# Causal and window mask for the local-attention scores written into PSUM by ScalarE instead of by an identity matmul on TensorE

A Trainium2 kernel in raw Bass, reviewed for correctness before it was run.

## The reference

~~~python
import numpy as np
import jax
import jax.numpy as jnp
def _softmax(x, axis=-1):
    return jax.nn.softmax(x, axis=axis)
def _gelu(x):
    return jax.nn.gelu(x, approximate=True)
def _silu(x):
    return jax.nn.silu(x)
def _sigmoid(x):
    return jax.nn.sigmoid(x)
def _layernorm(x, axis=-1, eps=1e-05):
    m = jnp.mean(x, axis=axis, keepdims=True)
    v = jnp.var(x, axis=axis, keepdims=True)
    return (x - m) / jnp.sqrt(v + eps)
def _scatter_add(tgt, idx, src, axis=0):
    return tgt.at[idx].add(src)
def _segment_sum(src, seg, n):
    return jax.ops.segment_sum(src, seg, n)
kernel_name = 'mk_seq_postln_d1_jaxref_r4_6d01df'
def setup_inputs(seed: int=0):
    np.random.seed(seed)
    _w = jnp.asarray
    def _L0_attn_setup():
        import jax, jax.numpy as jnp
        import numpy as np
        N_HEADS = 16
        key = jax.random.key(seed)
        ks = jax.random.split(key, 9)
        B, S, E = (2, 512, 256)
        s = 1.0 / np.sqrt(E)
        return {'x': jax.random.normal(ks[0], (B, S, E), jnp.float32), 'Wq': jax.random.normal(ks[1], (E, E), jnp.float32) * s, 'bq': jax.random.normal(ks[2], (E,), jnp.float32) * 0.01, 'Wk': jax.random.normal(ks[3], (E, E), jnp.float32) * s, 'bk': jax.random.normal(ks[4], (E,), jnp.float32) * 0.01, 'Wv': jax.random.normal(ks[5], (E, E), jnp.float32) * s, 'bv': jax.random.normal(ks[6], (E,), jnp.float32) * 0.01, 'Wo': jax.random.normal(ks[7], (E, E), jnp.float32) * s, 'bo': jax.random.normal(ks[8], (E,), jnp.float32) * 0.01}
    _L0_attn_in = _L0_attn_setup()
    def _L0_ffn_setup():
        import jax, jax.numpy as jnp
        import numpy as np
        DIM = 256
        DEPTH = 2
        HEADS = 8
        DIM_HEAD = 64
        WINDOW = 128
        INNER = HEADS * DIM_HEAD
        HID = int(DIM * 4 * 2 / 3)
        B, N = (2, 2048)
        QK_SCALE = 8.0
        def shift_token(t):
            t1, t2 = jnp.split(t, 2, axis=-1)
            t2 = jnp.pad(t2, ((0, 0), (1, 0), (0, 0)))[:, :-1]
            return jnp.concatenate([t1, t2], axis=-1)
        def l2norm(t):
            return t / jnp.clip(jnp.linalg.norm(t, axis=-1, keepdims=True), 1e-12)
        def rotate_half(x):
            x1, x2 = jnp.split(x, 2, axis=-1)
            return jnp.concatenate([-x2, x1], axis=-1)
        def rotary_xpos(q, k):
            n = q.shape[-2]
            half_idx = jnp.arange(0, DIM_HEAD, 2, dtype=jnp.float32)
            inv_freq = 1.0 / 10000.0 ** (half_idx / DIM_HEAD)
            t = jnp.arange(n, dtype=jnp.float32)
            freqs = t[:, None] * inv_freq[None, :]
            freqs = jnp.concatenate([freqs, freqs], axis=-1)
            base = (half_idx + 0.4 * DIM_HEAD) / (1.4 * DIM_HEAD)
            power = (t - n // 2) / float(WINDOW // 2)
            scale = base[None, :] ** power[:, None]
            scale = jnp.concatenate([scale, scale], axis=-1)
            cos, sin = (jnp.cos(freqs), jnp.sin(freqs))
            q = q * cos * scale + rotate_half(q) * sin * scale
            k = k * cos / scale + rotate_half(k) * sin / scale
            return (q, k)
        def local_attention(q, k, v):
            b, h, n, d = q.shape
            w = n // WINDOW
            bq = q.reshape(b, h, w, WINDOW, d) * QK_SCALE
            bk = k.reshape(b, h, w, WINDOW, d)
            bv = v.reshape(b, h, w, WINDOW, d)
            def look_around(t):
                p = jnp.pad(t, ((0, 0), (0, 0), (1, 0), (0, 0), (0, 0)))
                return jnp.concatenate([p[:, :, :w], p[:, :, 1:]], axis=3)
            bk, bv = (look_around(bk), look_around(bv))
            bt = jnp.arange(n).reshape(w, WINDOW)
            btp = jnp.pad(bt, ((1, 0), (0, 0)), constant_values=-1)
            btk = jnp.concatenate([btp[:w], btp[1:]], axis=1)
            sim = jnp.einsum('bhwid,bhwjd->bhwij', bq, bk)
            i = bt[:, :, None]
            j = btk[:, None, :]
            mask = (i < j) | (i > j + WINDOW) | (j == -1)
            sim = jnp.where(mask, -jnp.finfo(sim.dtype).max, sim)
            attn = jax.nn.softmax(sim, axis=-1)
            out = jnp.einsum('bhwij,bhwjd->bhwid', attn, bv)
            return out.reshape(b, h, n, d)
        def _layer(x, wqkv, qs, ksc, wo, lg, lb, w1, b1, w2, b2):
            b, n, _ = x.shape
            h = shift_token(x)
            qkv = h @ wqkv
            q, k, v = jnp.split(qkv, 3, axis=-1)
            to_heads = lambda t: t.reshape(b, n, HEADS, DIM_HEAD).transpose(0, 2, 1, 3)
            q, k, v = (to_heads(q), to_heads(k), to_heads(v))
            q = l2norm(q) * qs
            k = l2norm(k) * ksc
            q, k = rotary_xpos(q, k)
            o = local_attention(q, k, v)
            o = o.transpose(0, 2, 1, 3).reshape(b, n, INNER)
            x = x + o @ wo
            h = shift_token(x)
            mu = h.mean(-1, keepdims=True)
            var = h.var(-1, keepdims=True)
            h = (h - mu) / jnp.sqrt(var + 1e-05) * lg + lb
            h = h @ w1 + b1
            a, g = jnp.split(h, 2, axis=-1)
            h = a * jax.nn.gelu(g, approximate=False)
            x = x + h @ w2 + b2
            return x
        key = jax.random.key(seed)
        ks = jax.random.split(key, 6)
        return {'x': jax.random.normal(ks[0], (B, N, DIM), jnp.float32), 'wqkv': jax.random.normal(ks[1], (DEPTH, DIM, 3 * INNER), jnp.float32) * 0.02, 'q_scale': jnp.ones((DEPTH, DIM_HEAD), jnp.float32), 'k_scale': jnp.ones((DEPTH, DIM_HEAD), jnp.float32), 'wo': jax.random.normal(ks[2], (DEPTH, INNER, DIM), jnp.float32) * 0.02, 'ln_g': jnp.ones((DEPTH, DIM), jnp.float32), 'ln_b': jnp.zeros((DEPTH, DIM), jnp.float32), 'w1': jax.random.normal(ks[3], (DEPTH, DIM, 2 * HID), jnp.float32) * 0.02, 'b1': jnp.zeros((DEPTH, 2 * HID), jnp.float32), 'w2': jax.random.normal(ks[4], (DEPTH, HID, DIM), jnp.float32) * 0.02, 'b2': jnp.zeros((DEPTH, DIM), jnp.float32)}
    _L0_ffn_in = _L0_ffn_setup()
    _d = {'L0_attn_x': _L0_attn_in['x'], 'L0_attn_Wq': _L0_attn_in['Wq'], 'L0_attn_bq': _L0_attn_in['bq'], 'L0_attn_Wk': _L0_attn_in['Wk'], 'L0_attn_bk': _L0_attn_in['bk'], 'L0_attn_Wv': _L0_attn_in['Wv'], 'L0_attn_bv': _L0_attn_in['bv'], 'L0_attn_Wo': _L0_attn_in['Wo'], 'L0_attn_bo': _L0_attn_in['bo'], 'L0_ffn_wqkv': _L0_ffn_in['wqkv'], 'L0_ffn_q_scale': _L0_ffn_in['q_scale'], 'L0_ffn_k_scale': _L0_ffn_in['k_scale'], 'L0_ffn_wo': _L0_ffn_in['wo'], 'L0_ffn_ln_g': _L0_ffn_in['ln_g'], 'L0_ffn_ln_b': _L0_ffn_in['ln_b'], 'L0_ffn_w1': _L0_ffn_in['w1'], 'L0_ffn_b1': _L0_ffn_in['b1'], 'L0_ffn_w2': _L0_ffn_in['w2'], 'L0_ffn_b2': _L0_ffn_in['b2']}
    _x0 = _d['L0_attn_x']
    _d['L0_attn_x'] = jax.random.normal(jax.random.fold_in(jax.random.key(seed), 1), (16, 512, 256), dtype=_x0.dtype)
    del _x0
    return _d
def reference(L0_attn_x, L0_attn_Wq, L0_attn_bq, L0_attn_Wk, L0_attn_bk, L0_attn_Wv, L0_attn_bv, L0_attn_Wo, L0_attn_bo, L0_ffn_wqkv, L0_ffn_q_scale, L0_ffn_k_scale, L0_ffn_wo, L0_ffn_ln_g, L0_ffn_ln_b, L0_ffn_w1, L0_ffn_b1, L0_ffn_w2, L0_ffn_b2):
    def _L0_attn_ref(x, Wq, bq, Wk, bk, Wv, bv, Wo, bo):
        import jax, jax.numpy as jnp
        import numpy as np
        N_HEADS = 16
        B, S, E = x.shape
        H = N_HEADS
        D = E // H
        q = (x @ Wq.T + bq).reshape(B, S, H, D)
        k = (x @ Wk.T + bk).reshape(B, S, H, D)
        v = (x @ Wv.T + bv).reshape(B, S, H, D)
        scores = jnp.einsum('bqnd,bknd->bnqk', q, k) / jnp.sqrt(jnp.float32(D))
        attn = jax.nn.softmax(scores, axis=1)
        out = jnp.einsum('bnqk,bknd->bnqd', attn, v)
        out = out.transpose(0, 2, 1, 3).reshape(B, S, E)
        return out @ Wo.T + bo
    def _L0_ffn_ref(x, wqkv, q_scale, k_scale, wo, ln_g, ln_b, w1, b1, w2, b2):
        import jax, jax.numpy as jnp
        import numpy as np
        DIM = 256
        DEPTH = 2
        HEADS = 8
        DIM_HEAD = 64
        WINDOW = 128
        INNER = HEADS * DIM_HEAD
        HID = int(DIM * 4 * 2 / 3)
        B, N = (2, 2048)
        QK_SCALE = 8.0
        def shift_token(t):
            t1, t2 = jnp.split(t, 2, axis=-1)
            t2 = jnp.pad(t2, ((0, 0), (1, 0), (0, 0)))[:, :-1]
            return jnp.concatenate([t1, t2], axis=-1)
        def l2norm(t):
            return t / jnp.clip(jnp.linalg.norm(t, axis=-1, keepdims=True), 1e-12)
        def rotate_half(x):
            x1, x2 = jnp.split(x, 2, axis=-1)
            return jnp.concatenate([-x2, x1], axis=-1)
        def rotary_xpos(q, k):
            n = q.shape[-2]
            half_idx = jnp.arange(0, DIM_HEAD, 2, dtype=jnp.float32)
            inv_freq = 1.0 / 10000.0 ** (half_idx / DIM_HEAD)
            t = jnp.arange(n, dtype=jnp.float32)
            freqs = t[:, None] * inv_freq[None, :]
            freqs = jnp.concatenate([freqs, freqs], axis=-1)
            base = (half_idx + 0.4 * DIM_HEAD) / (1.4 * DIM_HEAD)
            power = (t - n // 2) / float(WINDOW // 2)
            scale = base[None, :] ** power[:, None]
            scale = jnp.concatenate([scale, scale], axis=-1)
            cos, sin = (jnp.cos(freqs), jnp.sin(freqs))
            q = q * cos * scale + rotate_half(q) * sin * scale
            k = k * cos / scale + rotate_half(k) * sin / scale
            return (q, k)
        def local_attention(q, k, v):
            b, h, n, d = q.shape
            w = n // WINDOW
            bq = q.reshape(b, h, w, WINDOW, d) * QK_SCALE
            bk = k.reshape(b, h, w, WINDOW, d)
            bv = v.reshape(b, h, w, WINDOW, d)
            def look_around(t):
                p = jnp.pad(t, ((0, 0), (0, 0), (1, 0), (0, 0), (0, 0)))
                return jnp.concatenate([p[:, :, :w], p[:, :, 1:]], axis=3)
            bk, bv = (look_around(bk), look_around(bv))
            bt = jnp.arange(n).reshape(w, WINDOW)
            btp = jnp.pad(bt, ((1, 0), (0, 0)), constant_values=-1)
            btk = jnp.concatenate([btp[:w], btp[1:]], axis=1)
            sim = jnp.einsum('bhwid,bhwjd->bhwij', bq, bk)
            i = bt[:, :, None]
            j = btk[:, None, :]
            mask = (i < j) | (i > j + WINDOW) | (j == -1)
            sim = jnp.where(mask, -jnp.finfo(sim.dtype).max, sim)
            attn = jax.nn.softmax(sim, axis=-1)
            out = jnp.einsum('bhwij,bhwjd->bhwid', attn, bv)
            return out.reshape(b, h, n, d)
        def _layer(x, wqkv, qs, ksc, wo, lg, lb, w1, b1, w2, b2):
            b, n, _ = x.shape
            h = shift_token(x)
            qkv = h @ wqkv
            q, k, v = jnp.split(qkv, 3, axis=-1)
            to_heads = lambda t: t.reshape(b, n, HEADS, DIM_HEAD).transpose(0, 2, 1, 3)
            q, k, v = (to_heads(q), to_heads(k), to_heads(v))
            q = l2norm(q) * qs
            k = l2norm(k) * ksc
            q, k = rotary_xpos(q, k)
            o = local_attention(q, k, v)
            o = o.transpose(0, 2, 1, 3).reshape(b, n, INNER)
            x = x + o @ wo
            h = shift_token(x)
            mu = h.mean(-1, keepdims=True)
            var = h.var(-1, keepdims=True)
            h = (h - mu) / jnp.sqrt(var + 1e-05) * lg + lb
            h = h @ w1 + b1
            a, g = jnp.split(h, 2, axis=-1)
            h = a * jax.nn.gelu(g, approximate=False)
            x = x + h @ w2 + b2
            return x
        for l in range(DEPTH):
            x = _layer(x, wqkv[l], q_scale[l], k_scale[l], wo[l], ln_g[l], ln_b[l], w1[l], b1[l], w2[l], b2[l])
        return x
    x = L0_attn_x
    x = _layernorm(x + _L0_attn_ref(x, L0_attn_Wq, L0_attn_bq, L0_attn_Wk, L0_attn_bk, L0_attn_Wv, L0_attn_bv, L0_attn_Wo, L0_attn_bo), axis=-1)
    x = _layernorm(x + _L0_ffn_ref(x, L0_ffn_wqkv, L0_ffn_q_scale, L0_ffn_k_scale, L0_ffn_wo, L0_ffn_ln_g, L0_ffn_ln_b, L0_ffn_w1, L0_ffn_b1, L0_ffn_w2, L0_ffn_b2), axis=-1)
    return x
_drawn_inputs = setup_inputs
def setup_inputs(seed=0):
    import zlib
    import numpy as np
    out = dict(_drawn_inputs(seed))
    spreads = {'L0_ffn_q_scale': (1.0, 0.6),
     'L0_ffn_k_scale': (1.0, 0.6),
     'L0_ffn_ln_g': (1.0, 0.6),
     'L0_ffn_ln_b': (0.0, 0.8),
     'L0_ffn_b1': (0.0, 0.8),
     'L0_ffn_b2': (0.0, 0.1)}
    factors = {'L0_attn_bq': 6.222, 'L0_attn_bk': 7.406, 'L0_attn_bo': 8.0}
    for name, (base, spread) in spreads.items():
        noise = np.random.default_rng([zlib.crc32(name.encode()), seed]).standard_normal(out[name].shape)
        drawn = base * np.exp(spread * noise) if base else spread * noise
        out[name] = jnp.asarray(drawn.astype(out[name].dtype))
    for name, factor in factors.items():
        out[name] = (out[name] * factor).astype(out[name].dtype)
    return out
~~~

## The kernel before

This version passed the check below.

Parts that the change does not touch are left out, as marked.

~~~python
from contextlib import ExitStack
import numpy as np
import concourse.bass as bass
from concourse import mybir
F32 = mybir.dt.float32
F32R = mybir.dt.float32r
BF16 = mybir.dt.bfloat16
ACT = mybir.ActivationFunctionType
ALU = mybir.AluOpType
AX = mybir.AxisListType
P = 128
SEQS, SEQ, CH = 16, 512, 256
TILES = SEQ // P
CT = CH // P
HEADS, HDIM = 16, 16
JH = HEADS // CT
UNITS = TILES * TILES
EPS = 1e-5
TERMS = [(0, 0), (0, 1), (1, 0), (1, 1), (0, 2), (2, 0), (1, 2), (2, 1)]
def need(engine, sem, value):
    if not (isinstance(value, int) and value <= 0):
        engine.wait_ge(sem, value)
# ... lines 23 to 28 left out
def head_attention(nc, ctx, x_in, w, x_out, consts, W0=None, raw=None):
    ident, identr, half = consts["ident"], consts["identr"], consts["minus_half"]
    ones_row, minus_identb = consts["ones_row"], consts["minus_identb"]
    def sb(name, shape, dtype=F32):
        return ctx.enter_context(nc.sbuf_tensor("a_" + name, shape, dtype))
    def sem(name):
        return ctx.enter_context(nc.semaphore("a_" + name))
    def bank(name, shape=(P, 512)):
        return ctx.enter_context(nc.psum_tensor("a_" + name, list(shape), F32))
# ... lines 38 to 48 left out
    NE = 4
# ... lines 50 to 58 left out
    S = bank("S", (P, HEADS, P))
    O = bank("O", (P, CT + 1, P))
    ZI = O[:, CT]
    YZ = bank("YZ", (P, 2, CH))
    Y = YZ[:, 0]
    Z = YZ[:, 1, :P]
    B = [bank("B0"), bank("B1")]
# ... lines 66 to 97 left out
    PACKED = 16 * 2 * len(TERMS)
    T_AT, V_AT, V_OUT_AT = 0, (12, 13, 14, 14), (14, 15)
    QK_AT = ((1, 2), (4, 5), (6, 8), (9, 10))
    READY_AT = tuple(at[1] for at in QK_AT)
    PARTS = 3
    DVE_HEADS = 11
    PACK_AT = tuple(u + 2 for u in READY_AT)
    X_AT = 2
    LAST_LAG = 9
# ... lines 107 to 125 left out
    ORDER = part_count_order()
    LESS = [(i, part) for u in range(UNITS) for i, part in less_at_of(READY_AT, u)]
# ... lines 128 to 130 left out
    def _(sp):
# ... lines 132 to 149 left out
        sp.dma_start(bv_rows[:], w["bv"].partition_broadcast(P)).then_inc(s_w, 16)
        sp.dma_start(bo_row[:], w["bo"].unsqueeze(0)).then_inc(s_w, 16)
        load_x(0)
        sp.wait_ge(s_bo, 5)
# ... lines 154 to 183 left out
    def _(pool):
        def sum_heads(n, u):
            U = UNITS * n + u
# ... lines 187 to 218 left out
    def _(act):
        def evacuate_xT(n):
            for ct in range(CT):
                act.wait_ge(s_pt, 8 * n + ct + 1)
                nc.scalar.activation(xT[:, ct], B[ct][:], ACT.Copy).then_inc(s_xT, 1)
        def part_of_qk(n, i, part):
            which, ot = divmod(i, CT)
# ... lines 226 to 241 left out
        def one(n, par, r):
            for u in units_of(n):
                if exists(n):
                    U = UNITS * n + u
                    need(act, s_av, U - NE + 1)
                    for b in range(4):
                        hs = slice(4 * b, 4 * b + 4)
                        act.wait_ge(s_sub, 4 * U + b + 1)
                        nc.scalar.activation(probs[u % NE][:, hs], S[:, hs], ACT.Exp, scale=HDIM ** -0.5).then_inc(s_exp, 1)
                parts_now = parts_at(u) if exists(n) and exists(n + 1) else []
                if exists(n) and exists(n + 1) and u == T_AT + 1:
# ... lines 253 to 256 left out
                if uu % TILES == TILES - 1 and exists(nn):
                    qt = uu // TILES
                    act.wait_ge(s_av, UNITS * nn + uu + 1)
                    need(act, s_Y, TILES * nn + qt - 1)
                    nc.scalar.activation(oT[qt % 2][:], O[:, 0:CT], ACT.Copy).then_inc(s_oT, 1)
                for i, part in parts_now[-1:]:
                    part_of_qk(n + 1, i, part)
# ... lines 264 to 268 left out
    def _(dve):
# ... lines 270 to 290 left out
        def one(n, par, r):
            for u in units_of(n):
                if exists(n):
                    U = UNITS * n + u
                    dve.wait_ge(s_S, U + 1)
                    need(dve, s_sub, 4 * U - 4)
                    nc.vector.tensor_reduce(out=negmax[u % 2][:], in_=S[:].rearrange("p h q -> p q h"),
                                            axis=AX.X, op=ALU.max, negate=True).then_inc(s_nm, 1)
                nn, back, uu = lagged(n, u, 3, UNITS)
                nr, _, ur = lagged(n, u, 5, UNITS)
                residual_now = ur % TILES == TILES - 1 and exists(nr)
                if exists(nn):
                    U = UNITS * nn + uu
# ... lines 304 to 350 left out
    def _(pe):
# ... lines 352 to 374 left out
        def less_part(n, i, part):
            which, ot = divmod(i, CT)
            pe.wait_ge(s_part, part_count(n, i, part))
            nc.tensor.matmul(B[ot][:], minus_identb[:], parts[which][:, part, ot], start=False, stop=True,
                             skip_group_check=True).then_inc(s_less, 1)
        def project_v(n, tile, k):
            j, t = divmod(tile, 2)
# ... lines 382 to 396 left out
        def scores_bank(n, par, r, u, b):
            U = UNITS * n + u
# ... lines 399 to 410 left out
        def less_max(U, u):
            pe.wait_ge(s_nm, U + 1)
            for b in range(4):
                nc.tensor.matmul(S[:, 4 * b:4 * b + 4], identr[:],
                                 negmax[u % 2][:].unsqueeze(1).to_broadcast([P, 4, P]),
                                 start=False, stop=True, skip_group_check=True).then_inc(s_sub, 1)
        def times_v(nn, uu, pn, part):
            qt, kt = uu // TILES, uu % TILES
# ... lines 419 to 435 left out
        def sum_z(nn, uu):
            U = UNITS * nn + uu
# ... lines 438 to 500 left out
def make_constants(nc, ctx):
    def sb(name, shape, dtype=F32):
        return ctx.enter_context(nc.sbuf_tensor("c_" + name, shape, dtype))
# ... lines 504 to 506 left out
    s_i = ctx.enter_context(nc.semaphore("c_identity"))
    with nc.Block() as block:
        @block.gpsimd
        def _(pool):
            nc.gpsimd.memset(c["minus_half"][:], -0.5).then_inc(s_i, 1)
            nc.gpsimd.memset(c["ones_row"][:], 1.0).then_inc(s_i, 1)
            nc.gpsimd.memset(c["ident"][:], 0.0).then_inc(s_i, 1)
            pool.wait_ge(s_i, 3)
            nc.gpsimd.affine_select(out=c["ident"][:], in_=c["ident"][:], compare_op=ALU.not_equal, fill=1.0, base=0,
                                    pattern=[[-1, P]], channel_multiplier=1).then_inc(s_i, 1)
        @block.vector
        def _(dve):
            dve.wait_ge(s_i, 4)
            nc.vector.tensor_copy(c["identr"][:], c["ident"][:]).then_inc(s_i, 1)
            nc.vector.tensor_copy(c["identb"][:], c["ident"][:]).then_inc(s_i, 1)
            nc.vector.tensor_scalar(c["minus_identb"][:], c["ident"][:], -1.0, None, ALU.mult).then_inc(s_i, 1)
            dve.wait_ge(s_i, 7)
    return c
LAYERS = 2
LHEADS, LDIM = 8, 64
INNER = LHEADS * LDIM
HID = int(CH * 4 * 2 / 3)
CHUNKS = -(-HID // P)
HC = -(-HID // CHUNKS)
LAST = HID - (CHUNKS - 1) * HC
ALL_SEQS = LAYERS * SEQS
ALL_TILES = ALL_SEQS * TILES
MASKED = -1e30
PAIRS = INNER // P
IH = INNER // P
def layer_of(n):
    return n // SEQS
def load_layer(nc, ctx, tag):
    def sb(name, shape, dtype=F32):
        return ctx.enter_context(nc.sbuf_tensor(f"w{tag}_" + name, shape, dtype))
    return {"o": sb("o", [P, IH, CH]), "w2": sb("w2", [P, CHUNKS, CH]),
            "b1": sb("b1", [P, 2, CHUNKS]), "ln_g": sb("g", [P, CT]), "ln_b": sb("b", [P, CT])}
LAYER_LOADS = 7
SPLITS = [("wqkv", 0), ("w1", 0), ("wqkv", 1), ("w1", 1)]
# ... lines 546 to 560 left out
def layers(nc, ctx, x_a, x_b, y_out, w, W, raw, consts):
    ident, half, identb = consts["ident"], consts["minus_half"], consts["identb"]
    def sb(name, shape, dtype=F32):
        return ctx.enter_context(nc.sbuf_tensor("b_" + name, shape, dtype))
    def sem(name):
        return ctx.enter_context(nc.semaphore("b_" + name))
    def bank(name, shape=(P, 512)):
        return ctx.enter_context(nc.psum_tensor("b_" + name, list(shape), F32))
# ... lines 569 to 572 left out
    srow = [sb(f"srow{i}", [P, 4, LDIM]) for i in range(LAYERS)]
    mask = [sb(f"mask{i}", [P, 2, P], BF16) for i in range(2)]
    zero_col = sb("zero_col", [P, 1])
    carrier = sb("carrier", [P, 1])
    HIGH, LOW = 0, 1
# ... lines 578 to 591 left out
    nb = [sb(f"nb{i}", [P, 4]) for i in range(2)]
    probs = [sb(f"p{i}", [P, 4, 2 * P]) for i in range(2)]
    rs = [sb(f"rs{i}", [P, LHEADS]) for i in range(2)]
    rinv = sb("rinv", [P, LHEADS])
    PT = [sb(f"PT{i}", [P, 4, 2 * P]) for i in range(2)]
# ... lines 597 to 611 left out
    X = [bank(f"X{i}") for i in range(3)]
    SB = bank("S", (P, 4, 2 * P))
    M = bank("M")
    F = [bank(f"F{i}", (P, 2, 2 * P)) for i in range(2)]
# ... lines 616 to 620 left out
    s_hT = sem("hT")
    s_hTe = sem("hT_evacuated")
    s_hTl = sem("hT_low")
    s_hnl = sem("hnT_low")
    s_raw = sem("raw_weights")
    s_high, s_split = sem("weights_high"), sem("weights_split")
    s_q, s_k, s_v = sem("q"), sem("k"), sem("v")
    s_sq = sem("squares")
    s_ve = sem("v_evacuated")
    s_rot = sem("rot_products")
    s_ss = sem("sums_of_squares")
    s_qr = sem("q_rotated")
    s_ks = sem("k_sum")
    s_rn = sem("norms")
    s_kr = sem("k_rotated")
    s_qkT = sem("qkT")
    s_qkTe = sem("qkT_evacuated")
    s_qkTl = sem("qkT_low")
    s_S = sem("scores")
    s_mx = sem("row_max")
    s_nb = sem("exp_bias")
    s_pr = sem("probs")
    s_PT = sem("probs_transposed")
    s_PTe = sem("PT_evacuated")
    s_AV = sem("av")
    s_ri = sem("row_sums_inverted")
    s_on = sem("o_normalised")
    s_oT = sem("oT")
    s_oTe = sem("oT_evacuated")
    s_wo = sem("o_projected")
    s_x2 = sem("x2")
    s_sh = [sem(f"shifted{i}") for i in range(TILES)]
    s_st = sem("ln_stats")
    s_rs = sem("ln_rstd")
    s_lsh = sem("ln_shift")
    s_hn = sem("ln_normed")
    s_F = sem("F")
# ... lines 658 to 667 left out
    WEIGHTS = 16 * (LAYER_LOADS + 1 + 8)
    block = ctx.enter_context(nc.Block())
    def split_weights(j):
        dst, cols = (wqkv, 3 * INNER) if SPLITS[j][0] == "wqkv" else (w1, 2 * HID)
        return raw[:, :, 0:cols], dst[:, HIGH], dst[:, LOW]
    def split_at(n, w_):
        return {(0, 2): 1, (SEQS - 1, 2): 2, (SEQS, 3): 3}.get((n, w_)) if isinstance(n, int) else None
    def output_half(n, w_):
        h, d = (1, 2) if w_ < 2 else (0, 1)
# ... lines 677 to 679 left out
    def gated(engine, unit, n, w_, t):
        h, _, m = output_half(n, w_)
        if not seq_exists(m):
            return
        cols = slice(t * P, (t + 1) * P)
        engine.wait_ge(s_ge, 2 * m + h + 1)
        engine.wait_ge(s_Fa, 3 * (TILES * m + 2 * h + 2))
        unit.tensor_tensor(a_sb[h][0:HC, 0:CHUNKS - 1, cols], a_sb[h][0:HC, 0:CHUNKS - 1, cols],
                           g_sb[h][0:HC, 0:CHUNKS - 1, cols], ALU.mult)
        unit.tensor_tensor(a_sb[h][0:LAST, CHUNKS - 1, cols], a_sb[h][0:LAST, CHUNKS - 1, cols],
                           g_sb[h][0:LAST, CHUNKS - 1, cols], ALU.mult).then_inc(s_um[t], 1)
    def tile_exists(t):
        return not isinstance(t, int) or 0 <= t < ALL_TILES
    def seq_exists(n):
        return not isinstance(n, int) or 0 <= n < ALL_SEQS
    def sequences(engine, one):
        def peeled(n):
            one(n, n % 2, n // 2, lambda d: (n + d) // SEQS)
        for n in range(4):
            peeled(n)
        for layer, first, end in ((0, 4, SEQS - 2), (1, SEQS + 2, 2 * SEQS - 2)):
            with engine.Fori(0, (end - first) // 2) as i:
                for j in range(2):
                    one(2 * i + (first + j), j, i + first // 2, lambda d: layer)
            for n in range(end, end + 4):
                peeled(n)
    def back(n, w, lag):
        return (n, w - lag) if w >= lag else (n - 1, w - lag + TILES)
    @block.sync
    def _(sp):
        def load_x(n, par, r, layer):
            src = x_a if layer == 0 else x_b
            s = n - layer * SEQS
            sp.dma_start(x_tok[par][:], src[bass.ts(s, 1), :, :].rearrange("a (t p) c -> p (a t) c", p=P)
                         ).then_inc(s_x[par], 16)
        start_layer_loads(sp, W[1], w, 1, s_w)
        sp.dma_start(base_tab[:], w["tab"].rearrange("(t p) k d -> p t k d", p=P)).then_inc(s_w, 16)
        H = LDIM // 2
        for layer in range(LAYERS):
            for i, name in enumerate(("q_scale", "k_scale")):
                row = w[name][layer]
                sp.dma_start(srow[layer][:, 2 * i], row.partition_broadcast(P)).then_inc(s_w, 16)
                swapped = w[name + "_swapped"][layer]
                sp.dma_start(srow[layer][:, 2 * i + 1], swapped.partition_broadcast(P)).then_inc(s_w, 16)
        load_x(0, 0, 0, 0)
        def one(n, par, r, layer):
            for w_ in range(TILES):
                T = TILES * n + w_
                j = {(0, 0): 1, (0, 3): 2, (SEQS - 1, 3): 3}.get((n, w_)) if isinstance(n, int) else None
                if j is not None:
                    sp.wait_ge(s_split, j)
                    load_raw(sp, raw, w, j, s_raw)
# ... lines 732 to 740 left out
                if w_ % 2 == 0:
                    h, d, m = finished_half(n, w_)
                    if seq_exists(m):
# ... lines 744 to 749 left out
                        sp.dma_start(dst[bass.ts(s, 1), h * 2 * P:(h + 1) * 2 * P, :].rearrange("a (t p) c -> p (a t) c", p=P),
                                     src[:]).then_inc(s_stored[h], 16)
                if w_ == (2 if isinstance(n, int) and n == SEQS + 1 else 1) and seq_exists(n + 1) and seq_exists(n):
                    need(sp, s_x2, TILES * n)
                    if isinstance(n, int) and SEQS <= n + 1 <= SEQS + 2:
                        for h in range(2):
                            sp.wait_ge(s_stored[h], 16 * (n - SEQS + 2 if n + 1 < SEQS + 2 else SEQS))
                    load_x(n + 1, 1 - par, None, layer(1))
                if w_ % 2 == 1:
                    h, d, m = output_half(n, w_)
                    if seq_exists(m) and layer(-d) == LAYERS - 1:
                        sp.wait_ge(s_stored[h], 16 * m)
                        sp.dma_start(x0[h][:], x_a[bass.ts(m - SEQS, 1), h * 2 * P:(h + 1) * 2 * P, :]
                                     .rearrange("a (t p) c -> p (a t) c", p=P)).then_inc(s_x0[h], 16)
                if isinstance(n, int) and n == ALL_SEQS + 1 and w_ == 2:
                    break
        sequences(sp, one)
# ... lines 767 to 769 left out
    def _(pool):
# ... lines 771 to 780 left out
        for i in range(2):
            nc.gpsimd.memset(hT1[i][:].bitcast(F32), 0.0).then_inc(s_c, 1)
            nc.gpsimd.memset(a_sb[i][:], 1.0).then_inc(s_c, 1)
            nc.gpsimd.memset(mask[i][:], 0.0).then_inc(s_c, 1)
        nc.gpsimd.memset(hs[:], 0.0).then_inc(s_c, 1)
        pool.wait_ge(s_c, 8)
        for i in range(2):
            nc.gpsimd.affine_select(out=mask[i][:, i], in_=mask[i][:, i], compare_op=ALU.is_ge, fill=MASKED, base=0,
                                    pattern=[[-1, P]], channel_multiplier=1).then_inc(s_c, 1)
            nc.gpsimd.affine_select(out=mask[i][:, 1 - i], in_=mask[i][:, 1 - i], compare_op=ALU.is_ge, fill=MASKED,
                                    base=0, pattern=[[1, P]], channel_multiplier=-1).then_inc(s_c, 1)
        rotate(0)
        norms(0, 0)
        def one(n, par, r, layer):
            for w_ in range(TILES):
                T = TILES * n + w_
# ... lines 797 to 817 left out
                if w_ % 2 == 0:
                    gated(pool, nc.gpsimd, n, w_, 1)
                if isinstance(n, int) and n == ALL_SEQS + 1 and w_ == 2:
                    break
        sequences(pool, one)
    @block.scalar
    def _(act):
        def evacuate_hT(T, n, w_, layer):
            act.wait_ge(s_hT, T + 2)
            if tile_exists(T + 1):
                p = (w_ + 1) % 2
                nc.scalar.activation(hT0[p][:, HIGH], X[2][:, 0:P], ACT.Copy)
                nc.scalar.activation(hT1[p][:, HIGH, 1:P + 1], X[2][:, P:2 * P], ACT.Copy)
                last_col = zero_col[:] if (w_ + 1) % TILES == TILES - 1 else X[2][:, 2 * P - 1:2 * P]
                last = nc.scalar.activation(hT1[1 - p][:, HIGH, 0:1], last_col, ACT.Copy)
            if tile_exists(T - 2):
                n2, w2_ = back(n, w_, 2)
# ... lines 835 to 853 left out
        def evacuate_v(t, w_):
            act.wait_ge(s_v, t + 1)
            need(act, s_AV, t - 2)
            nc.scalar.activation(v[:, w_], X[2][:], ACT.Copy).then_inc(s_ve, 1)
        def gate(T, i, w_, layer):
            c = 3 * (w_ % 2) + i
# ... lines 860 to 863 left out
        def split_high(j):
# ... lines 865 to 869 left out
            src, high, _ = split_weights(j)
            nc.scalar.activation(high, src, ACT.Copy).then_inc(s_high, 1)
        split_high(0)
        act.wait_ge(s_w, WEIGHTS)
# ... lines 874 to 877 left out
        def one(n, par, r, layer):
            for w_ in range(TILES):
                T = TILES * n + w_
# ... lines 881 to 884 left out
                if live:
                    act.wait_ge(s_qkT, 2 * T + 1)
                    nc.scalar.activation(qT[:, HIGH], X[0][:].rearrange("p (b q) -> p b q", q=P), ACT.Copy).then_inc(s_qkTe, 1)
                    act.wait_ge(s_qkT, 2 * T + 2)
                    nc.scalar.activation(kT[:, HIGH, :, p], X[1][:].rearrange("p (b q) -> p b q", q=P), ACT.Copy
                                         ).then_inc(s_qkTe, 1)
                if feed:
                    gate(T, 0, w_, layer)
                if tile_exists(T + 1) or tile_exists(T - 2):
                    evacuate_hT(T, n, w_, layer)
                if tile_exists(T - 1):
                    act.wait_ge(s_oT, T)
                    nc.scalar.activation(oT[:], M[:], ACT.Copy).then_inc(s_oTe, 1)
                if live:
                    exps(T, w_, 0)
                if tile_exists(T + 1):
                    squares(T + 1)
                if live:
                    act.wait_ge(s_PT, 2 * T + 1)
                    evacuate_PT(w_, 0)
                if w_ % 2 == 0:
                    h, d = (1, 2) if w_ == 0 else (0, 1)
                    m = n - d
                    if seq_exists(m):
                        act.wait_ge(s_Fg, 3 * (TILES * m + 2 * h + 2))
                        nc.scalar.activation(g_sb[h][0:HC, 0:CHUNKS - 1], g_sb[h][0:HC, 0:CHUNKS - 1], ACT.Gelu)
                        nc.scalar.activation(g_sb[h][0:LAST, CHUNKS - 1], g_sb[h][0:LAST, CHUNKS - 1], ACT.Gelu
                                             ).then_inc(s_ge, 1)
                if feed:
                    gate(T, 1, w_, layer)
                if live:
                    exps(T, w_, 1)
                if tile_exists(T + 1):
                    evacuate_v(T + 1, (w_ + 1) % TILES)
                if feed:
                    gate(T, 2, w_, layer)
                if live:
                    act.wait_ge(s_PT, 2 * T + 2)
                    evacuate_PT(w_, 1)
                if split_at(n, w_) is not None:
                    split_high(split_at(n, w_))
                if isinstance(n, int) and n == ALL_SEQS + 1 and w_ == 2:
                    break
        def keys(w_):
            return slice(0, P) if w_ == 0 else slice(0, 2 * P)
        def exps(T, w_, hf):
            act.wait_ge(s_nb, 2 * T + hf + 1)
            for e in range(2):
                for ps in range(2):
                    i, h = 2 * e + ps, 4 * hf + 2 * ps + e
                    last = nc.scalar.activation(probs[hf][:, i, keys(w_)], SB[:, i, keys(w_)], ACT.Exp,
                                                bias=nb[hf][:, i:i + 1], scale=rn[w_ % 2][:, h:h + 1],
                                                accum_out=rs[w_ % 2][:, h:h + 1])
            last.then_inc(s_pr, 1)
        def evacuate_PT(w_, hf):
            nc.scalar.activation(PT[hf][:, :, keys(w_)], SB[:, :, keys(w_)], ACT.Copy).then_inc(s_PTe, 1)
        sequences(act, one)
    @block.vector
    def _(dve):
        def rot_products(t, w_, layer):
            for i in range(2):
                dve.wait_ge(s_sq, 2 * t + i + 1)
                need(dve, s_qkT, 2 * t - 1 + i)
                src = X[i][:].rearrange("p (h d) -> p h d", d=LDIM)
                rows = tab[layer][:, w_]
                cos = rows[:, 2 * i].unsqueeze(1).to_broadcast([P, LHEADS, LDIM])
                sin = rows[:, 2 * i + 1].unsqueeze(1).to_broadcast([P, LHEADS, LDIM])
                H = LDIM // 2
                nc.vector.tensor_tensor(t1[i][:], src, cos, ALU.mult)
                nc.vector.tensor_tensor(t2[i][:, :, 0:H], src[:, :, H:LDIM], sin[:, :, 0:H], ALU.mult)
                nc.vector.tensor_tensor(t2[i][:, :, H:LDIM], src[:, :, 0:H], sin[:, :, H:LDIM], ALU.mult
                                        ).then_inc(s_rot, 1)
            nc.vector.tensor_reduce(out=ss[:].rearrange("p (a h) -> p a h", a=2), in_=sq[:], axis=AX.X, op=ALU.add
# ... lines 958 to 961 left out
        def scale_k(t, p):
            dve.wait_ge(s_rn, t + 1)
            nc.vector.tensor_tensor(t1[1][:], t1[1][:], rn[p][:, LHEADS:2 * LHEADS].unsqueeze(2)
                                    .to_broadcast([P, LHEADS, LDIM]), ALU.mult).then_inc(s_kr, 1)
        def low_qkT(T, i, p):
            dst, high = ((qT[:, LOW], qT[:, HIGH]), (kT[:, LOW, :, p], kT[:, HIGH, :, p]))[i]
            dve.wait_ge(s_qkTe, 2 * T + i + 1)
            nc.vector.tensor_tensor(dst, X[i][:].rearrange("p (b q) -> p b q", q=P), high, ALU.subtract
                                    ).then_inc(s_qkTl, 1)
        def row_max(T, w_, hf):
            cols = slice(0, P) if w_ == 0 else slice(0, 2 * P)
            dve.wait_ge(s_S, 2 * T + hf + 1)
            nc.vector.tensor_reduce(out=mx[:], in_=SB[:, :, cols], axis=AX.X, op=ALU.max).then_inc(s_mx, 1)
            dve.wait_ge(s_mx, 2 * T + hf + 1)
            nc.vector.scalar_tensor_tensor(
                out=nb[hf][:].rearrange("p (e s) -> p e s", e=2), in0=mx[:].rearrange("p (e s) -> p e s", e=2),
                scalar=-1.0, in1=rn[w_ % 2][:, 4 * hf:4 * hf + 4].rearrange("p (s e) -> p e s", e=2),
                op0=ALU.mult, op1=ALU.mult).then_inc(s_nb, 1)
        def value(T, i, w_, layer):
# ... lines 981 to 1008 left out
        def one(n, par, r, layer):
            for w_ in range(TILES):
                T = TILES * n + w_
# ... lines 1012 to 1024 left out
                if tile_exists(T - 1):
# ... lines 1026 to 1028 left out
                    nc.vector.tensor_tensor(o_n[:].rearrange("p (h d) -> p h d", d=LDIM),
                                            M[:].rearrange("p (h d) -> p h d", d=LDIM),
                                            rinv[:].unsqueeze(2).to_broadcast([P, LHEADS, LDIM]), ALU.mult
                                            ).then_inc(s_on, 1)
                if tile_exists(T + 1):
# ... lines 1034 to 1071 left out
                if seq_exists(m):
                    t, pm = w_ % 2, par if d == 2 else 1 - par
                    dve.wait_ge(s_w2, 4 * m + 2 * h + t + 1)
                    if t == 0 and not (isinstance(m, int) and m == 0):
                        dve.wait_ge(s_stored[h], 16 * m)
                    nc.vector.tensor_tensor(xo[h][:, t], F[1][:, t], x2[pm][:, 2 * h + t], ALU.add).then_inc(s_xo, 1)
                if split_at(n, w_) is not None:
                    split_low(split_at(n, w_))
                if isinstance(n, int) and n == ALL_SEQS + 1 and w_ == 2:
                    break
        def finished(n, w_, layer):
# ... lines 1083 to 1105 left out
        sequences(dve, one)
    @block.tensor
    def _(pe):
        PART_PAIRS = [(HIGH, HIGH), (HIGH, LOW), (LOW, HIGH)]
        def keys(w_):
            return slice(0, P) if w_ == 0 else slice(0, 2 * P)
        def transpose_h(T, n, w_, par):
            need(pe, s_ve, min(T + 1, ALL_TILES) if isinstance(T, int) else T + 1)
            if not (isinstance(T, int) and T < 0):
                pe.wait_ge(s_hTe, T + 1)
            if tile_exists(T + 1):
# ... lines 1117 to 1120 left out
                for ct in range(CT):
                    last = nc.tensor.transpose(X[2][:, ct * P:(ct + 1) * P], x_tok[pn][:, wn, ct * P:(ct + 1) * P], ident[:])
            if tile_exists(T - 2):
                pe.wait_ge(s_hn, T - 1)
                for ct in range(CT):
                    last = nc.tensor.transpose(X[2][:, (2 + ct) * P:(3 + ct) * P], hn[:, ct * P:(ct + 1) * P], ident[:])
            last.then_inc(s_hT, 1)
        counts = {}
        def x_count(n, pn):
            return 16 * (n // 2 + 1) if isinstance(n, int) else counts["next"]
        def projection_ready(t, layer):
            pe.wait_ge(s_hTl, t + 1)
            if isinstance(t, int) and t % (TILES * SEQS) == 0:
                pe.wait_ge(s_split, SPLITS.index(("wqkv", layer)) + 1)
            need(pe, s_qkTl, 2 * t)
        def project(i, signal):
            for k in range(CT):
                for a, b in PART_PAIRS:
                    last = nc.tensor.matmul(X[i][:], hT_of(k, a), wqkv[:, b, k, i * INNER:(i + 1) * INNER],
                                            start=(k == 0 and (a, b) == PART_PAIRS[0]),
                                            stop=(k == CT - 1 and (a, b) == PART_PAIRS[-1]))
            last.then_inc(signal, 1)
        tile_parity = {}
        def hT_of(k, part):
            p = tile_parity["next"]
            return hT0[p][:, part] if k == 0 else hT1[p][:, part, 0:P]
        def scores(T, w_, hf):
            need(pe, s_PTe, 2 * T + hf)
            cols = keys(w_)
            m = mask[w_ % 2][:].rearrange("p a q -> p (a q)")[:, cols]
            for e in range(2):
                nc.tensor.matmul(SB[:, 2 * e:2 * e + 2, cols], identb[:],
                                 m.unsqueeze(1).to_broadcast([P, 2, cols.stop]), start=True, stop=False,
                                 skip_group_check=True)
            if hf == 0:
                pe.wait_ge(s_qkTl, 2 * T + 2)
            for ps in range(2):
                for e in range(2):
                    rows = slice(64 * e, 64 * e + 64)
                    for a, b in PART_PAIRS:
                        last = nc.tensor.matmul(SB[:, 2 * e + ps, cols], qT[rows, a, 2 * hf + ps],
                                                kT[rows, b, 2 * hf + ps].rearrange("p a q -> p (a q)")[:, cols],
                                                start=False, stop=True, skip_group_check=True)
            last.then_inc(s_S, 1)
        def transpose_probs(T, w_, hf):
            pe.wait_ge(s_pr, 2 * T + hf + 1)
            for i in range(4):
                for a in range(1 if w_ == 0 else 2):
                    last = nc.tensor.transpose(SB[:, i, a * P:(a + 1) * P], probs[hf][:, i, a * P:(a + 1) * P], ident[:])
            last.then_inc(s_PT, 1)
        def times_v(t, w_, hf):
            pe.wait_ge(s_PTe, 2 * t + hf + 1)
            slots = 1 if w_ == 0 else 2
            for e in range(2):
                for ps in range(2):
                    i, h = 2 * e + ps, 4 * hf + 2 * ps + e
                    for a in range(slots):
                        first = hf == 0 and i == 0 and a == 0
                        last = nc.tensor.matmul(M[:, h * LDIM:(h + 1) * LDIM], PT[hf][:, i, a * P:(a + 1) * P],
                                                v[:, w_ if a == w_ % 2 else w_ - 1, h * LDIM:(h + 1) * LDIM], start=first,
                                                stop=(hf == 1 and i == 3 and a == slots - 1), skip_group_check=True)
            if hf == 1:
                last.then_inc(s_AV, 1)
        def hidden(T, i, w_, layer):
            f = 3 * (T - TILES) + i
            c, hf = 3 * (w_ % 2) + i, w_ // 2
            if i == 0:
                if w_ % 2 == 0:
                    pe.wait_ge(s_hnl, T - 2)
                if isinstance(T, int) and T % (TILES * SEQS) == TILES:
                    pe.wait_ge(s_split, SPLITS.index(("w1", layer(-1))) + 1)
                need(pe, s_Fa, f)
            elif i == 1:
# ... lines 1194 to 1198 left out
            for part in range(2):
                for k in range(CT):
                    col = part * HID + c * HC
                    for a, b in PART_PAIRS:
                        last = nc.tensor.matmul(F[i % 2][0:size, part], w1[:, a, k, col:col + size],
                                                hnT[:, b, k, hf * 2 * P:(hf + 1) * 2 * P],
                                                start=(k == 0 and (a, b) == PART_PAIRS[0]),
                                                stop=(k == CT - 1 and (a, b) == PART_PAIRS[-1]))
# ... lines 1207 to 1215 left out
        def one(n, par, r, layer):
            for w_ in range(TILES):
                T = TILES * n + w_
                live, feed = tile_exists(T), seq_exists(n - 1)
                counts["next"] = 16 * (r + 1 + par)
                tile_parity["next"] = (w_ + 1) % 2
                if live:
                    pe.wait_ge(s_qr, T + 1)
                    for b in range(PAIRS):
                        last = nc.tensor.transpose(X[0][:, b * P:(b + 1) * P], t1[0][:, 2 * b:2 * b + 2].rearrange("p h d -> p (h d)"), ident[:])
                    last.then_inc(s_qkT, 1)
                    pe.wait_ge(s_kr, T + 1)
                    for b in range(PAIRS):
                        last = nc.tensor.transpose(X[1][:, b * P:(b + 1) * P], t1[1][:, 2 * b:2 * b + 2].rearrange("p h d -> p (h d)"), ident[:])
                    last.then_inc(s_qkT, 1)
                if feed:
                    hidden(T, 0, w_, layer)
                if tile_exists(T + 1) or tile_exists(T - 2):
                    transpose_h(T, n, w_, par)
                if tile_exists(T - 1):
                    n1, w1_ = back(n, w_, 1)
                    times_v(T - 1, w1_, 1)
                if live:
                    scores(T, w_, 0)
                if tile_exists(T - 1):
                    pe.wait_ge(s_on, T)
                    for b in range(IH):
                        last = nc.tensor.transpose(M[:, b * P:(b + 1) * P], o_n[:, b * P:(b + 1) * P], ident[:])
                    last.then_inc(s_oT, 1)
                if tile_exists(T + 1):
                    projection_ready(T + 1, layer(0 if w_ < 3 else 1))
                    project(0, s_q)
                if tile_exists(T - 1):
                    pe.wait_ge(s_oTe, T)
                    wo = W[layer(0 if w_ >= 1 else -1)]["o"]
                    for b in range(IH):
                        last = nc.tensor.matmul(M[:, 0:CH], oT[:, b], wo[:, b], start=(b == 0), stop=(b == IH - 1))
                    last.then_inc(s_wo, 1)
                if tile_exists(T + 1):
                    project(1, s_k)
                if live:
                    transpose_probs(T, w_, 0)
                if feed:
                    hidden(T, 1, w_, layer)
                if live:
                    scores(T, w_, 1)
                    need(pe, s_x2, T)
                    pe.wait_ge(s_ve, T + 1)
                    times_v(T, w_, 0)
                if tile_exists(T + 1):
                    project(2, s_v)
                if feed:
                    hidden(T, 2, w_, layer)
                h, d, m = output_half(n, w_)
                if seq_exists(m):
                    t = w_ % 2
                    pe.wait_ge(s_um[t], 2 * m + h + 1)
                    if feed:
                        pe.wait_ge(s_Fa, 3 * (T - TILES) + 2)
                    else:
                        pe.wait_ge(s_xo, T - 6)
                    for c in range(CHUNKS):
                        rows = HC if c < CHUNKS - 1 else LAST + 1
                        last = nc.tensor.matmul(F[1][:, t], a_sb[h][0:rows, c, t * P:(t + 1) * P],
                                                W[layer(-d)]["w2"][0:rows, c], start=(c == 0), stop=(c == CHUNKS - 1))
                    last.then_inc(s_w2, 1)
                if live:
                    transpose_probs(T, w_, 1)
                if isinstance(n, int) and n == ALL_SEQS + 1 and w_ == 2:
                    break
        sequences(pe, one)
# ... lines 1287 to 1297 left out
def build(nc, w, y_out):
    x_a = nc.dram_tensor("x_after_heads", (SEQS, SEQ, CH), F32).ap()
    x_b = nc.dram_tensor("x_after_layer", (SEQS, SEQ, CH), F32).ap()
    with ExitStack() as ctx:
        consts = make_constants(nc, ctx)
        W0 = load_layer(nc, ctx, 0)
        raw = ctx.enter_context(nc.sbuf_tensor("raw_weights", [P, CT, 3 * INNER], F32))
# ... lines 1305 to 1309 left out
def kernel(**inputs):
# ... lines 1311 to 1333 left out
    arrays = {name: np.ascontiguousarray(a) for name, a in arrays.items()}
    nc = bacc.Bacc("TRN2", target_bir_lowering=False, num_devices=1)
    w = {name: nc.dram_tensor(f"in_{name}", a.shape, F32, kind="ExternalInput").ap() for name, a in arrays.items()}
    out = nc.dram_tensor("out_0", (SEQS, SEQ, CH), F32, kind="ExternalOutput").ap()
# ... lines 1338 to 1341 left out
~~~

## The change

In the two local-attention layers, TensorE seeds the score banks `SB` with the mask through identity matmuls before the score matmuls accumulate. The change moves most of that seeding to ScalarE, which copies the mask into `SB` right after it has evacuated the transposed probabilities, and signals `s_mk`. The score matmuls then accumulate onto it, using written-bits left by the preceding probability transposes, which now start once per bank so that the bits of all their columns stay set. The two cases whose columns lack suitable bits, the first half of the first tile and the first half of window 1, keep the identity matmul.

~~~diff
--- before.py
+++ after.py
@@ -635,8 +635,9 @@
     s_kr = sem("k_rotated")
     s_qkT = sem("qkT")
     s_qkTe = sem("qkT_evacuated")
     s_qkTl = sem("qkT_low")
+    s_mk = sem("masked")
     s_S = sem("scores")
     s_mx = sem("row_max")
     s_nb = sem("exp_bias")
     s_pr = sem("probs")
@@ -702,8 +703,16 @@
                 for j in range(2):
                     one(2 * i + (first + j), j, i + first // 2, lambda d: layer)
             for n in range(end, end + 4):
                 peeled(n)
+    MASKED_BY_ACT = [(w_, hf) for w_ in range(TILES) for hf in range(2) if (w_, hf) != (1, 0)]
+    def masked_by_act(T, w_, hf):
+        return (w_, hf) != (1, 0) and not (isinstance(T, int) and T == 0 and hf == 0)
+    def masked_count(n, w_, hf):
+        return len(MASKED_BY_ACT) * n + MASKED_BY_ACT.index((w_, hf))
+    def mask_of(w_):
+        keys = P if w_ == 0 else 2 * P
+        return mask[w_ % 2][:].rearrange("p a q -> p (a q)")[:, 0:keys], keys
     def back(n, w, lag):
         return (n, w - lag) if w >= lag else (n - 1, w - lag + TILES)
     @block.sync
     def _(sp):
@@ -901,8 +910,9 @@
                     squares(T + 1)
                 if live:
                     act.wait_ge(s_PT, 2 * T + 1)
                     evacuate_PT(w_, 0)
+                    put_mask(T, w_, 1)
                 if w_ % 2 == 0:
                     h, d = (1, 2) if w_ == 0 else (0, 1)
                     m = n - d
                     if seq_exists(m):
@@ -920,8 +930,10 @@
                     gate(T, 2, w_, layer)
                 if live:
                     act.wait_ge(s_PT, 2 * T + 2)
                     evacuate_PT(w_, 1)
+                    if tile_exists(T + 1) and (w_ + 1) % TILES != 1:
+                        put_mask(T + 1, (w_ + 1) % TILES, 0)
                 if split_at(n, w_) is not None:
                     split_high(split_at(n, w_))
                 if isinstance(n, int) and n == ALL_SEQS + 1 and w_ == 2:
                     break
@@ -935,8 +947,13 @@
                     last = nc.scalar.activation(probs[hf][:, i, keys(w_)], SB[:, i, keys(w_)], ACT.Exp,
                                                 bias=nb[hf][:, i:i + 1], scale=rn[w_ % 2][:, h:h + 1],
                                                 accum_out=rs[w_ % 2][:, h:h + 1])
             last.then_inc(s_pr, 1)
+        def put_mask(T, w_, hf):
+            assert masked_by_act(T, w_, hf)
+            m, keys = mask_of(w_)
+            nc.scalar.activation(SB[:, :, 0:keys], m.unsqueeze(1).to_broadcast([P, 4, keys]), ACT.Copy
+                                 ).then_inc(s_mk, 1)
         def evacuate_PT(w_, hf):
             nc.scalar.activation(PT[hf][:, :, keys(w_)], SB[:, :, keys(w_)], ACT.Copy).then_inc(s_PTe, 1)
         sequences(act, one)
     @block.vector
@@ -1143,16 +1160,19 @@
         tile_parity = {}
         def hT_of(k, part):
             p = tile_parity["next"]
             return hT0[p][:, part] if k == 0 else hT1[p][:, part, 0:P]
-        def scores(T, w_, hf):
-            need(pe, s_PTe, 2 * T + hf)
+        def scores(T, n, w_, hf):
             cols = keys(w_)
-            m = mask[w_ % 2][:].rearrange("p a q -> p (a q)")[:, cols]
-            for e in range(2):
-                nc.tensor.matmul(SB[:, 2 * e:2 * e + 2, cols], identb[:],
-                                 m.unsqueeze(1).to_broadcast([P, 2, cols.stop]), start=True, stop=False,
-                                 skip_group_check=True)
+            if masked_by_act(T, w_, hf):
+                pe.wait_ge(s_mk, masked_count(n, w_, hf))
+            else:
+                need(pe, s_PTe, 2 * T + hf)
+                m, _ = mask_of(w_)
+                for e in range(2):
+                    nc.tensor.matmul(SB[:, 2 * e:2 * e + 2, cols], identb[:],
+                                     m.unsqueeze(1).to_broadcast([P, 2, cols.stop]), start=True, stop=False,
+                                     skip_group_check=True)
             if hf == 0:
                 pe.wait_ge(s_qkTl, 2 * T + 2)
             for ps in range(2):
                 for e in range(2):
@@ -1165,9 +1185,11 @@
         def transpose_probs(T, w_, hf):
             pe.wait_ge(s_pr, 2 * T + hf + 1)
             for i in range(4):
                 for a in range(1 if w_ == 0 else 2):
-                    last = nc.tensor.transpose(SB[:, i, a * P:(a + 1) * P], probs[hf][:, i, a * P:(a + 1) * P], ident[:])
+                    last = nc.tensor.matmul(SB[:, i, a * P:(a + 1) * P], probs[hf][:, i, a * P:(a + 1) * P], ident[:],
+                                            start=(i % 2 == 0 and a == 0), stop=False, is_transpose=True,
+                                            skip_group_check=True)
             last.then_inc(s_PT, 1)
         def times_v(t, w_, hf):
             pe.wait_ge(s_PTe, 2 * t + hf + 1)
             slots = 1 if w_ == 0 else 2
@@ -1235,9 +1257,9 @@
                 if tile_exists(T - 1):
                     n1, w1_ = back(n, w_, 1)
                     times_v(T - 1, w1_, 1)
                 if live:
-                    scores(T, w_, 0)
+                    scores(T, n, w_, 0)
                 if tile_exists(T - 1):
                     pe.wait_ge(s_on, T)
                     for b in range(IH):
                         last = nc.tensor.transpose(M[:, b * P:(b + 1) * P], o_n[:, b * P:(b + 1) * P], ident[:])
@@ -1257,9 +1279,9 @@
                     transpose_probs(T, w_, 0)
                 if feed:
                     hidden(T, 1, w_, layer)
                 if live:
-                    scores(T, w_, 1)
+                    scores(T, n, w_, 1)
                     need(pe, s_x2, T)
                     pe.wait_ge(s_ve, T + 1)
                     times_v(T, w_, 0)
                 if tile_exists(T + 1):
~~~

## The check

The check is the build for the chip, then a run in the instruction-level simulator with its race detector on. The run must end, and the outputs must be finite and agree with the reference within bounds. The ways it can end:

A. it passes
B. a data race: two accesses to the same memory (SBUF, PSUM or DRAM) that nothing orders, a PSUM bank conflict among them
C. a semaphore race: a wait that different increments can meet, or an increment or clear that is not ordered with a wait and can change what the wait sees
D. deadlock or hang: instructions wait on each other for ever, whether the build finds the cycle, the simulator stops, or the run times out
E. NaN or inf turns up in an output or on the way
F. wrong values: finite, but they differ from the reference by more than the check allows
G. a read of memory that was never written or still holds another tile's data, or an access out of bounds
H. the build refuses the kernel: no space, an operand or instruction that the hardware rules do not allow, or a check of the builder such as low-precision accumulation
I. the chip stops the program with an error

## The review, before the run

**Written-bits (the riskiest part).** `SB` is `(P, 4, 2 * P)` fp32, which is two banks: slots 0–1 and slots 2–3. The score matmuls use `start=False`, so the mask survives only where the bits are set. The Trainium skill's PSUM page says ScalarE writes neither set nor clear these bits, and an fp32 transpose does set them. The old transposes each started, so each wiped its bank's bits. The new ones use `start=(i % 2 == 0 and a == 0)`.
- Slot 0 (or 2) clears its bank. The later transposes find clear bits, overwrite and set them, so nothing accumulates onto stale scores.
- Windows 1–3 set all 256 columns of each slot. Window 0 sets only columns 0:128.
- (0,0) follows (3,1), where all bits are set. (0,1) follows (0,0) and needs only 0:128.
- (1,0) follows (0,1) and would find 128:256 clear. It is excluded and keeps the `start=True` identity matmul.
- (1,1), (2,x) and (3,x) follow full-width transposes.
- Tile 0, half 0 has no predecessor and is also excluded.

PSUM is full (X 3, SB 2, M 1, F 2), and no other tensor's start reaches the two `SB` banks. `times_v` already relies on one start per bank on `M`.

**Counts of `s_mk`.** The order of puts is (0,1), (1,1), (2,0), (2,1), (3,0), (3,1), then (0,0) of the next sequence. `MASKED_BY_ACT` has seven entries, and the missing put at T = 0 makes the required count 7n + index.
- n=0: (0,1) waits for 1 and (1,1) for 2.
- n=16, (0,0): 6 + 15·7 + 1 = 112 = 7·16 + 0.

No wait is for zero. The symbolic form is linear in `n`, like the other waits. The last tile makes no put for T+1 because of `tile_exists(T + 1)`. The assertion in `put_mask` holds at both call sites.

**Ordering on `SB`.**
- The transposes finish before ScalarE touches the banks: `act.wait_ge(s_PT, 2 * T + 1)`, and `+ 2` for half 1.
- VectorE's `row_max` read precedes `s_nb`, which precedes `exps`, `s_pr` and the transposes.
- `put_mask` follows `evacuate_PT` on the same in-order engine. This is write-after-read, not read-after-write, and no other engine uses the banks then.
- TensorE resumes at `pe.wait_ge(s_mk, ...)`, which comes later than the old `s_PTe` wait. A single increment already covers earlier ScalarE reads in `exps`.
- The (1,0) case keeps `need(pe, s_PTe, ...)`, and no put is in flight there.

**Deadlock.** Each put directly follows an evacuation that TensorE already had to await, and it adds no ScalarE wait. No cycle appears.

**Reading `mask`.** Pool writes it once. ScalarE first reads it after `s_PT`, which follows TensorE's own masked scores for tile 0. Any startup wait TensorE makes on Pool therefore carries over. That wait is in the left-out lines, but TensorE already needed it.

**Shapes and dtypes.** The output is fp32 `[P, 4, keys]` and the input is a step-0 broadcast of bf16. The fp32 PSUM write is legal for ScalarE, and `evacuate_PT` already spans both banks in one instruction. The local `keys` in `put_mask` does not disturb the function `keys`. `PT` evacuation and the `s_PTe` wait in `times_v` are unchanged.

**Numerics.** The same bf16 mask values of 0 and about -1e30 are the seed, and the same three products are added.

**Least trusted place.** The rewritten transpose combines `is_transpose=True`, `start=False` and `stop=False` and is read without a stop. It needs the builder to accept that form, `skip_group_check` to cover it, and the simulator to set bits for fp32 transposes. If the bits were not set, the mask would be overwritten and values would be wrong. Second is the ScalarE read followed by a ScalarE write with no wait between.

Chances: A 78%, B 6%, C 1%, D 2%, E 1%, F 7%, G 1%, H 4%, I 0%.

Forecast: A

## The result

The version failed with a data race.

~~~text
RaceCondition: Single-core race (core 0)
WRITE(b_S) without proper synchronization with prior op READ(b_S) which is Activation instruction #1395, but this WRITE is only synchronized with Activation instructions through #1392.
Prior Instruction I-12710 : ACT Activation wait:S[b_probs_transposed]>=1 out=[dt.float32@b_PT0_set:[[1024, 128], [256, 4], [1, 128]]] in=[dt.float32@b_S_set:[[1024, 128], [256, 4], [1, 128]], 0, 1, 0] func=ActivationFunctionType.Copy  update:S[b_PT_evacuated]++1
Current Instruction I-12711 : ACT Activation out=[dt.float32@b_S_set:[[1024, 128], [256, 4], [1, 128]]] in=[dt.bfloat16@b_mask0_set:[[256, 128], [0, 4], [1, 128]], 0, 1, 0] func=ActivationFunctionType.Copy  update:S[b_masked]++1
~~~

## The repair

A later version passed the same check. Against the failing version:

~~~diff
--- before.py
+++ after.py
@@ -945,18 +945,19 @@
                 for ps in range(2):
                     i, h = 2 * e + ps, 4 * hf + 2 * ps + e
                     last = nc.scalar.activation(probs[hf][:, i, keys(w_)], SB[:, i, keys(w_)], ACT.Exp,
                                                 bias=nb[hf][:, i:i + 1], scale=rn[w_ % 2][:, h:h + 1],
                                                 accum_out=rs[w_ % 2][:, h:h + 1])
             last.then_inc(s_pr, 1)
         def put_mask(T, w_, hf):
             assert masked_by_act(T, w_, hf)
             m, keys = mask_of(w_)
+            act.wait_ge(s_PTe, 2 * T + hf)
             nc.scalar.activation(SB[:, :, 0:keys], m.unsqueeze(1).to_broadcast([P, 4, keys]), ACT.Copy
                                  ).then_inc(s_mk, 1)
         def evacuate_PT(w_, hf):
             nc.scalar.activation(PT[hf][:, :, keys(w_)], SB[:, :, keys(w_)], ACT.Copy).then_inc(s_PTe, 1)
         sequences(act, one)
     @block.vector
     def _(dve):
         def rot_products(t, w_, layer):
             for i in range(2):
~~~

## Why

The fault is in the two places where ScalarE now reads `SB` and then overwrites it. For half 1 the lines are `evacuate_PT(w_, 0)` followed at once by `put_mask(T, w_, 1)`. For the next tile's half 0 they are `evacuate_PT(w_, 1)` followed by `put_mask(T + 1, (w_ + 1) % TILES, 0)`. The first instruction of each pair reads `SB[:, :, keys(w_)]`. The second writes `SB[:, :, 0:keys]`, which is the same bytes or overlapping ones. No wait stands between them.

Before the change the same hazard existed between two engines and was covered. ScalarE read `SB` in `evacuate_PT` and incremented `s_PTe`. TensorE then executed `need(pe, s_PTe, 2 * T + hf)` before its identity matmuls overwrote the banks. The change moved the write to ScalarE but left that wait in the `else` branch of `scores`, on TensorE. The new writer received no counterpart. Issue order on one engine was left to stand in for completion.

The message can be placed exactly.
- The prior instruction waits for `b_probs_transposed` at 1, so `2 * T + 1` is 1 and T is 0. Its output is `b_PT0`, half 0, and its width of 128 is that of window 0.
- The current instruction reads `b_mask0` at width 128 and has no wait printed. It is `put_mask(0, 0, 1)`, the first call of `put_mask` there is.

The phrase "only synchronized with Activation instructions through #1392" also fits. By the message, issue order alone did not count #1395 as finished for the write; earlier ScalarE instructions count where a chain of waits reaches them. The last exponential of `exps(T, w_, 0)` increments `s_pr`, TensorE waits for that in `transpose_probs`, and ScalarE waits for the resulting `s_PT`. That chain covers ScalarE's work up to the exponentials. `squares(T + 1)` is issued next, and the evacuation after it is #1395. A count of two instructions in `squares` would make #1392 the last exponential. That agrees with `dve.wait_ge(s_sq, 2 * t + i + 1)`, but the body of `squares` is not printed.

The repair is one line, `act.wait_ge(s_PTe, 2 * T + hf)` in `put_mask`. `evacuate_PT` increments `s_PTe` once per half.
- At `put_mask(T, w_, 1)` the value is 2T + 1, which is reached only when the half-0 evacuation of tile T has completed.
- At `put_mask(T + 1, …, 0)` it is 2(T + 1) = 2T + 2, which is reached only when the half-1 evacuation of tile T has completed.

Each wait names the evacuation issued just before it. That evacuation does not depend on the put, so the wait cannot close a cycle. This is a cure: the write really waits for the read to finish. It also keeps the order for TensorE, because `s_mk` rises only after the evacuation is complete.

The repair touches nothing else. The written-bits scheme in `transpose_probs`, the counts of `s_mk` and the mask shapes stay as they were, and that version passes. They had no part in the failure.

The failing run stopped at the first such pair. That the later pairs, half 0 included, would have been reported too follows from the code but was not run.

## On a chip

Nothing shown settles this. The Trainium skill's page "ScalarE: Activation LUTs" says that back-to-back ACTIVATEs overlap by about 93 ns, so the two instructions need not be fully separate. No page measures a ScalarE write that follows a ScalarE read of the same PSUM bytes, and since both walk the banks in the same order, the write may trail the read harmlessly, though after window 3 the put covers 128 columns of each slot where the read covers 256.

## The review in hindsight

The step that went wrong is "`put_mask` follows `evacuate_PT` on the same in-order engine. This is write-after-read, not read-after-write, and no other engine uses the banks then." It assumed that issue order on ScalarE counts as ordering for a write after a read. No line was quoted for that, although every other item in the list named a wait or a semaphore.

The code hinted against it. The `dve.wait_ge(s_mx, 2 * T + hf + 1)` between two VectorE instructions in `row_max`, and `pool.wait_ge(s_i, 3)` in `make_constants`, show that this kernel orders dependent instructions of one engine by semaphore. Both cover a read after a write, the case the review set apart, so they are a hint and not proof. The diff also shows `need(pe, s_PTe, 2 * T + hf)` narrowed to the `else` branch. Asking what now carries that edge for the moved write leads straight to the missing wait.

The review did name the pair as second-least trusted, "the ScalarE read followed by a ScalarE write with no wait between", but gave B only 6% and forecast A. Its work on the written-bits and on the `s_mk` counts was sound: the repaired version kept both and passed.

## What to carry to other kernels

When a write moves from one engine to another, list the waits that protected it at the old place and find each of them at the new one. If the new writer is the engine that last read the buffer, the old cross-engine wait becomes a same-engine wait. It does not become unnecessary: the race detector rejected a ScalarE write after a ScalarE read of the same PSUM bytes with no semaphore wait between them. Check whether the completion semaphore that the read already increments can carry the wait, at the value the read brings it to; here it did.
